# A change to a kernel

A Trainium2 kernel in raw Bass. Each change is traced through the code before it is run; then its result is given, and at the end why.

## The inputs

From the reference program:

~~~python
kernel_name = 'mk_decoder_preln_d1_seqx_r4_f1fa40'
~~~

The reference program's inputs, by name, type and shape:

~~~text
x: float32 [8, 256, 512]
ctx_2048: float32 [8, 256, 512]
mask_Bx1x2048_fk1: float32 [8, 1, 512]
L0_attn_W_qkv: float32 [8192, 512]
L0_attn_W_z: float32 [4096, 512]
L0_attn_W_b: float32 [32, 512]
L0_attn_W_a: float32 [32, 512]
L0_attn_conv_w: float32 [8192, 1, 4]
L0_attn_dt_bias: float32 [32]
L0_attn_A_log: float32 [32]
L0_attn_norm_w: float32 [128]
L0_attn_W_out: float32 [512, 4096]
L0_xattn_Wq: float32 [256, 256]
L0_xattn_bq: float32 [256]
L0_xattn_Wk: float32 [256, 256]
L0_xattn_bk: float32 [256]
L0_xattn_Wv: float32 [256, 256]
L0_xattn_bv: float32 [256]
L0_ffn_W1: float32 [2048, 512]
L0_ffn_W2: float32 [512, 2048]
L0_ffn_W3: float32 [2048, 512]
~~~

## The kernel

This version passes the check below. Parts that the changes do not touch are left out, as marked.

~~~python
from contextlib import ExitStack
import numpy as np
import concourse.bass as bass
from concourse import mybir
F32 = mybir.dt.float32
F32R = mybir.dt.float32r
F16 = mybir.dt.float16
ALU = mybir.AluOpType
ACT = mybir.ActivationFunctionType
AX_X = mybir.AxisListType.X
P = 128
BATCH, SEQ, HID = 8, 256, 512
# ... lines 13 to 15 left out
HK, PV, TAPS = 16, 2, 4
# ... lines 17 to 36 left out
        self.sem, self.n = sem, per_round
# ... lines 38 to 55 left out
    def sem(self, name):
        return self.nc.alloc_semaphore(name)
    def event(self, name, per_round=1):
        return Event(self.sem(name), per_round)
def layernorm_transposed(nc, tag, x_all, cols, xh, xl, load=None):
    with ExitStack() as ctx:
# ... lines 62 to 68 left out
        loaded = m.sem(tag + "loaded")
# ... lines 70 to 79 left out
        if load is not None:
            @block.sync
            def _(sp):
                load(sp, loaded)
        @block.vector
        def _(dve):
            if n_loads:
                dve.wait_ge(loaded, 16 * n_loads)
# ... lines 88 to 116 left out
        def _(act):
            act.preload_act_table_set(LOG_EXP)
            act.wait_ge(mv_done, TILES)
            act.activation(lnv[:, :], mv[:, :, 1], ACT.Ln, bias=cols["ln_eps"]).then_inc(lnv_done, 1)
            act.wait_ge(lnv_done, 1)
            act.activation(rstd[:, :], lnv[:, :], ACT.Exp, scale=-0.5).then_inc(rstd_done, 1)
            for i in range(TILES):
                act.wait_ge(turned, i + 1)
                act.activation(xh[:, :, bass.ds(i * P, P)],
                               bank[i % 4][:, :].rearrange("p (k t) -> p k t", k=KT), ACT.Copy).then_inc(hi_done, 1)
        @block.tensor
        def _(pe):
            def four(r):
                for u in range(4):
# ... lines 131 to 134 left out
                    for k in range(KT):
                        t = pe.transpose(bank[u][:, k * P:(k + 1) * P], xn[u][:, k * P:(k + 1) * P], cols["ident"])
# ... lines 137 to 140 left out
def gates(nc, xh, xl, wab_d, gate_const, cols, beta, decay):
    with ExitStack() as ctx:
# ... lines 143 to 150 left out
        sp = m.sb("gate_sp", [P, TILES, NV])
# ... lines 152 to 155 left out
        loaded, split, product, taken, turned, copied, step, astep = (m.sem(n) for n in (
# ... lines 157 to 160 left out
        def _(sync):
            sync.dma_start(w[:, :, :], wab_d).then_inc(loaded, 16)
        @block.tensor
        def _(pe):
# ... lines 165 to 175 left out
            for i in range(TILES):
                pe.wait_ge(taken, i * P // WIN + 1)
                pe.transpose(bank[i // 8][:, (i % 8) * 2 * NV:(i % 8 + 1) * 2 * NV], gt[:, i * P:(i + 1) * P],
                             cols["ident"][0:2 * NV, 0:2 * NV]).then_inc(turned, 1)
        @block.vector
        def _(dve):
            dve.wait_ge(loaded, 16)
# ... lines 183 to 186 left out
            bias = gate_const[:, 0, :].unsqueeze(1).to_broadcast([P, TILES, NV])
# ... lines 188 to 199 left out
            dve.scalar_tensor_tensor(out=decay[:, :, :], in0=v[:, :, :], scalar=-1.0,
                                     in1=ea[:, :].unsqueeze(1).to_broadcast([P, TILES, NV]),
                                     op0=ALU.mult, op1=ALU.mult).then_inc(step, 1)
        @block.scalar
        def _(act):
            act.preload_act_table_set(LOG_EXP)
            for w in range(NSEC):
                act.wait_ge(product, w + 1)
                act.activation(gt[:, w * WIN:(w + 1) * WIN], wide[w % 2][0:2 * NV, :], ACT.Copy).then_inc(taken, 1)
            for j in range(2):
                act.wait_ge(turned, 8 * (j + 1))
                act.activation(g[:, j * 8:(j + 1) * 8, :], bank[j][:, :].rearrange("p (i h) -> p i h", i=8),
                               ACT.Copy).then_inc(copied, 1)
            act.wait_ge(copied, 2)
            act.activation(eb[:, :, :], g[:, :, 0:NV], ACT.Exp, scale=-1.0).then_inc(astep, 1)
# ... lines 215 to 218 left out
            act.activation(sp[:, :, :], sp[:, :, :], ACT.Ln, bias=cols["one"]).then_inc(astep, 1)
def delta_net(nc, y_all, xh, xl, w_d, conv_w, cols, kmask, lmask, half_mask, mgt, beta, decay):
    with ExitStack() as ctx:
# ... lines 222 to 280 left out
        ident, ident16, ones = cols["ident"], cols["ident16"], cols["ones"]
# ... lines 282 to 316 left out
        def pe_norms(pe, t):
            E["ksq"].wait(pe, t, 0)
            pe.matmul(ms[0][:, :], ones, ksq[:, :], start=True, stop=True).then_inc(E["kssp"].sem, 1)
# ... lines 320 to 332 left out
        def pe_decay(pe, t, q, s):
# ... lines 334 to 340 left out
            pe.matmul(out[:, P:SEQ], ones, z[:, SEQ:TRI], start=False, stop=False, skip_group_check=True)
# ... lines 342 to 351 left out
        def pe_out_norms(pe, s, p, more):
# ... lines 353 to 355 left out
            pe.matmul(ms[p][:, :], ones, osq[p][:, :], start=True, stop=True).then_inc(E["oss"].sem, 1)
# ... lines 357 to 502 left out
        def act_conv(act, t, j):
# ... lines 504 to 510 left out
            act.activation(cin[j % 2][:, :, TAPS - 1:],
                           pj[j % 2][:, :].rearrange("p (b t) -> p b t", b=2), ACT.Copy)\
               .then_inc(E["cin"].sem, 1)
            act.activation(cv[j][:, :], pj[j % 2][:, :], ACT.Copy,
                           scale=conv_t[:, j * TAPS + TAPS - 1:(j + 1) * TAPS])\
               .then_inc(E["c3"].sem, 1)
        def act_gate(act, s, p):
            E["pz"].wait(act, s, p)
            E["sz"].wait_before(act, s)
            act.activation(ez[p][:, :], pj[p][:, :], ACT.Exp, scale=-1.0).then_inc(E["ez"].sem, 1)
            E["g2"].wait_before(act, s)
            act.activation(sz[p][:, :], pj[p][:, :], ACT.Copy).then_inc(E["zc"].sem, 1)
        def act_sigmoid(act, s, p):
# ... lines 524 to 526 left out
            act.activation(ez[p][:, :], ez[p][:, :], ACT.Exp, scale=-1.0).then_inc(E["rz"].sem, 1)
# ... lines 528 to 532 left out
        def act_norms(act, t):
            E["kss"].wait(act, t, 0)
            act.activation(krn[:, :], krn[:, :], ACT.Ln, scale=SS_SCALE).then_inc(E["kln"].sem, 1)
            E["kln"].wait(act, t, 0)
            act.activation(krn[:, :], krn[:, :], ACT.Exp, scale=-0.5, bias=cols["half_ln_scale"])\
               .then_inc(E["krn"].sem, 1)
        def act_out_norms(act, s, p):
            E["oss"].wait(act, s, p)
            act.activation(gat[p][:, :], ms[p][:, :], ACT.Ln, scale=1.0 / P, bias=cols["rms_eps"])\
               .then_inc(E["oln"].sem, 1)
            E["oln"].wait(act, s, p)
            act.activation(gat[p][:, :], gat[p][:, :], ACT.Exp, scale=-0.5).then_inc(E["ors"].sem, 1)
# ... lines 545 to 548 left out
        def act_round_gated(act, s, p):
            E["g2"].wait(act, s, p)
            act.activation(g_hi[p][:, :], gat[p][:, :], ACT.Copy).then_inc(E["ghi"].sem, 1)
        def act_section(act, s, bp, hk, prev, nxt):
# ... lines 553 to 557 left out
            for c in range(2):
                E["vt"].wait(act, s, c)
                act.activation(v_t[:, c, :], pj[c][:, :], ACT.Copy).then_inc(E["vc"].sem, 1)
# ... lines 561 to 563 left out
            for c in range(2):
# ... lines 565 to 567 left out
                act.activation(t_i[c], tu_bank[c][:, :], ACT.Copy).then_inc(E["tc"].sem, 1)
            if nxt:
                act_conv(act, s + 1, KEY)
            for lv in range(1, LEVELS):
                for c in range(2):
                    E["tu"].wait(act, s, 2 * (lv - 1) + c)
                    if lv < LEVELS - 1:
                        act.activation(half_pair(c, lv),
                                       tu_bank[c][:, :].rearrange("p (a n i) -> p a n i", a=2, i=1 << lv), ACT.Copy)\
                           .then_inc(E["tc"].sem, 1)
                    else:
                        act.activation(u_f[:, c, :], tu_bank[c][:, :], ACT.Copy).then_inc(E["uc"].sem, 1)
# ... lines 580 to 584 left out
                if lv == 4:
                    E["vc"].wait(act, s, 0)
                    act.activation(v_r[:, :], v_t[:, 0, :], ACT.Copy).then_inc(E["vr"].sem, 1)
# ... lines 588 to 590 left out
            act.activation(d0[:, :], xp[0][:, :], ACT.Copy).then_inc(E["d0"].sem, 1)
# ... lines 592 to 598 left out
            act.activation(d0[:, :], xp[0][:, :], ACT.Copy).then_inc(E["d0"].sem, 1)
# ... lines 600 to 664 left out
        def dve_a(dve, s):
# ... lines 666 to 672 left out
                                             op0=ALU.mult, op1=ALU.mult).then_inc(E["at"].sem, 1)
            E["at"].wait(dve, s, 7)
            for c, sl in enumerate((slice(0, P), slice(SEQ, TRI))):
                dve.scalar_tensor_tensor(out=by_mat(a_n[:, c, :]), in0=a_t[:, :, sl], scalar=-1.0,
                                         in1=ident.unsqueeze(1).to_broadcast([P, NM, P]), op0=ALU.mult,
                                         op1=ALU.add).then_inc(E["an"].sem, 1)
            for c in range(2):
                E["an"].wait(dve, s, c)
                dve.tensor_tensor(by_mat(u_i[c]), by_mat(a_n[:, c, :]),
                                  lmask[:, :].unsqueeze(1).to_broadcast([P, NM, P]), ALU.mult)\
# ... lines 683 to 689 left out
        def dve_gated(dve, s):
            for p in range(PV):
                E["ors"].wait(dve, s, p)
                dve.scalar_tensor_tensor(out=gat[p][:, :], in0=xp[p][:, :], scalar=cols["norm_w"], in1=gat[p][:, :],
# ... lines 694 to 717 left out
        def dve_section(dve, s, bp, hk, prev, nxt):
# ... lines 719 to 726 left out
            for lv in range(1, LEVELS):
                if lv in (5, 6) and prev:
                    dve_y(dve, s + -1, prev[1], 2 * lv - 9)
                for c in range(2):
# ... lines 731 to 733 left out
                    keep = half_mask[:, lv - 1, :].rearrange("p (n i) -> p n i", i=1 << lv).unsqueeze(1)
                    dve.tensor_tensor(out, of, keep.to_broadcast([P, NM, P >> (lv + 1), 1 << lv]), ALU.mult)\
# ... lines 736 to 812 left out
                    section(eng, Section(hk, bp), bp, hk, prev, nxt)
            prologue(eng)
            head(0, True, False)
            with eng.Fori(1, HK - 1) as hk:
                head(hk, False, False)
            head(HK - 1, False, True)
            epilogue(eng, Section(HK - 1, NSEC - 1), HK - 1)
        def load_weights(sp, hk, first):
            for j in range(PIECES):
                if j >= RING:
                    w_split.wait(sp, hk, 2 * (j - RING) + 1)
                elif not first:
                    w_split.wait(sp, hk - 1, 2 * (j + PIECES - RING) + 1)
                sp.dma_start(w_raw[:, j % RING, :], w_d[hk, j]).then_inc(w_loaded[j % RING].sem, 16)
        @block.sync
        def _(sp):
            load_weights(sp, 0, True)
            with sp.Fori(1, HK) as hk:
                load_weights(sp, hk, False)
        def split_weights(pool, hk, first):
            for j in range(PIECES):
                hi, lo = (w_hi[:, j, :], w_lo[:, j, :]) if j < CHUNKS else (wo_hi[:, j - CHUNKS, :],
                                                                            wo_lo[:, j - CHUNKS, :])
                w_loaded[j % RING].wait(pool, hk, 16 * (j // RING) + 15)
                if not first and j < CHUNKS:
                    E["pj" if j < GATE else "pz"].wait(pool, hk * NSEC - 1, j % 4)
                elif not first:
                    E["y"].wait_before(pool, hk * NSEC)
                raw = w_raw[:, j % RING, :]
                pool.tensor_copy(hi, raw).then_inc(w_split.sem, 1)
                w_split.wait(pool, hk, 2 * j)
                pool.tensor_tensor(lo, raw, hi.bitcast(F32), ALU.subtract).then_inc(w_split.sem, 1)
        @block.gpsimd
        def _(pool):
            for i in range(2):
                pool.memset(cin[i][:, :, 0:TAPS - 1], 0.0).then_inc(pads, 1)
            pool.memset(dec[:, :, 0:1], 1.0).then_inc(pads, 1)
            split_weights(pool, 0, True)
            for x in x_l[0] + x_l[1]:
                pool.tensor_copy(by_mat(x[:, :]), ident16.unsqueeze(1).to_broadcast([P, NM, P])).then_inc(ones_set, 1)
            for hk in range(1, HK):
                split_weights(pool, hk, False)
        @block.scalar
        def _(act):
            act.preload_act_table_set(LOG_EXP)
            run(act, act_prologue, act_section, act_epilogue)
        @block.tensor
        def _(pe):
            run(pe, pe_prologue, pe_section, pe_epilogue)
        @block.vector
        def _(dve):
            run(dve, dve_prologue, dve_section, dve_epilogue)
def row_stats(nc, tag, x_all, cols, mv, rstd):
    with ExitStack() as ctx:
        m = Memory(nc, ctx)
        stats = m.sb(tag + "stats", [P, TILES, 6])
        lnv = m.sb(tag + "lnv", [P, TILES])
        stats_done, mv_done, lnv_done, rstd_done = (m.sem(tag + n) for n in ("stats_done", "mv_done", "lnv_done",
                                                                             "rstd_done"))
        block = ctx.enter_context(nc.Block())
        @block.vector
        def _(dve):
            with dve.Fori(0, TILES) as i:
                dve.bn_stats(stats[:, bass.ds(i, 1), :].rearrange("p a b -> p (a b)"),
                             x_all[:, bass.ds(i, 1), :].rearrange("p a b -> p (a b)")).then_inc(stats_done, 1)
            dve.wait_ge(stats_done, TILES)
            for i in range(TILES):
                dve.bn_aggr(mv[:, i, :], stats[:, i, :]).then_inc(mv_done, 1)
        @block.scalar
        def _(act):
            act.preload_act_table_set(LOG_EXP)
            act.wait_ge(mv_done, TILES)
            act.activation(lnv[:, :], mv[:, :, 1], ACT.Ln, bias=cols["ln_eps"]).then_inc(lnv_done, 1)
            act.wait_ge(lnv_done, 1)
            act.activation(rstd[:, :], lnv[:, :], ACT.Exp, scale=-0.5).then_inc(rstd_done, 1)
            act.wait_ge(rstd_done, 1)
XS, XH, XD = 256, 16, 16
HH = XH // 2
QD = HH // 2
UNITS = 2 * BATCH
# ... lines 893 to 899 stand in the diff
        mv = m.sb("x_mv", [P, TILES, 2])
        rstd = m.sb("x_rstd", [P, TILES])
        row_stats(nc, "x_", x_all, cols, mv, rstd)
        wq, wk, wv = (m.sb(n, [P, 2, XS]) for n in ("wq", "wk", "wv"))
        bqk = m.sb("bqk", [P, 2, 2])
        bv = m.sb("bv", [P, XS])
        sel = m.sb("sel", [4, 2])
        mcol = m.sb("mask_col", [P, BATCH, 4])
        tn = m.sb("target", [P, 2, HID])
        src = m.sb("source", [P, 2, HID])
        mbp = m.sb("mask_prep", [P, HID])
        mbq = m.sb("mask_quarter", [P, HID])
        mr4 = m.sb("mask_rows", [4, HID])
        mval = m.sb("mask_val", [4, 2, HID])
        mhi = m.sb("mask_hi", [4, 2, HID], F32R)
        mst = m.sb("mask_stack", [4, 2, HID], F32R)
        mhi_s = m.sb("mask_hi_sel", [4, 2, HID])
        qk_full = [m.sb(n, [P, HID]) for n in ("q_full", "k_full")]
        qk_hi = [m.sb(n, [P, HID], F32R) for n in ("q_hi", "k_hi")]
        qk_lo = [m.sb(n, [P, HID], F32R) for n in ("q_lo", "k_lo")]
        vsb = m.sb("v_sb", [P, 4, P])
        qs = [m.sb(f"q_stack{i}", [K_ROWS, HH, HID], F32R) for i in range(2)]
        ks = [m.sb(f"k_stack{i}", [K_ROWS, HH, HID], F32R) for i in range(2)]
        vz = [m.sb(f"v_placed{i}", [P, 4, HH, 2 * XD]) for i in range(2)]
        dz = m.sb("ones_placed", [P, 2, 2 * XD])
        RP = 8
        pt = m.sb("probs", [P, RP, HID])
        mx = [m.sb(f"row_max{i}", [P, 8]) for i in range(2)]
        mxh = m.sb("neg_max_hi", [8, P], F32R)
        mxl = m.sb("neg_max_lo", [8, P], F32R)
        num = m.sb("numerators", [P, HID])
        den = m.sb("denominators", [P, HID])
        rd = m.sb("recip_den", [P, HID])
        mbf = m.sb("mask_final", [P, HID])
        parts_d = nc.dram_tensor("qk_parts", [2, 2, 2, P, HID], F32).ap()
        max_d = nc.dram_tensor("row_maxima", [2, 8, P], F32).ap()
        s2 = [m.ps(f"s2_{i}") for i in range(2)]
        s1 = [m.ps(f"s1_{i}") for i in range(2)]
        av_n, av_d = m.ps("av_num"), m.ps("av_den")
        pb, turn = m.ps("prep"), m.ps("turn")
        E = {n: m.event("x_" + n, k) for n, k in dict(
            tn=2, src=32, mb=16, mr4=16, mbq=1, mval=2, mhi=2, mhs=2, mst=2,
# ... lines 942 to 948 stand in the diff
        def batches(eng, start, unit):
            start(eng)
            for f in range(2):
                unit(eng, f, 0, f, True, True)
            with eng.Fori(1, BATCH - 1) as b:
                for f in range(2):
                    unit(eng, b * 2 + f, b, f, True, True)
            for f in range(2):
                unit(eng, (BATCH - 1) * 2 + f, BATCH - 1, f, f == 0, False)
        @block.sync
        def _(sp):
            for dst, key in ((wq[:, :, :], "x_wq"), (wk[:, :, :], "x_wk"), (wv[:, :, :], "x_wv"),
# ... lines 961 to 966 stand in the diff
            def load(b, first):
                if not first:
                    E["pv"].wait(sp, b * 2 - 1, 0)
                    E["full"].wait(sp, b * 2 - 1, 1)
                sp.dma_start(src[:, :, :], a["ctx"][b]).then_inc(E["src"].sem, 32)
                sp.dma_start(mbp[:, :], a["mask"][b].to_broadcast([P, HID])).then_inc(E["mb"].sem, 16)
                sp.dma_start(mr4[:, :], a["mask"][b].to_broadcast([4, HID])).then_inc(E["mr4"].sem, 16)
            def parts(u, f, side):
                E["hi"].wait(sp, u, side)
                sp.dma_start(parts_d[f, side, 0], qk_hi[side][:, :].bitcast(F32)).then_inc(E["sw"].sem, 16)
                E["lo"].wait(sp, u, side)
                sp.dma_start(parts_d[f, side, 1], qk_lo[side][:, :].bitcast(F32)).then_inc(E["sw"].sem, 16)
            def stack(u, b, f, e, before):
                if before is not None:
                    E["s2"].wait(sp, before, 16 * e + 15)
                elif u:
                    E["s1"].wait(sp, 0, 16 * e)
                E["sw"].wait(sp, u, 63)
                done = E["st0"] if e == 0 else E["st1"]
                for r in range(4):
                    for side, dst in ((0, qs[f]), (1, ks[f])):
                        part = (r >> 1) if side == 0 else (r & 1)
                        sp.dma_start(dst[r * XD:(r + 1) * XD, e:HH:2, :].bitcast(F32),
                                     parts_d[f, side, part].rearrange("(j e d) t -> e d j t", e=2, d=XD)[e])\
                            .then_inc(done.sem, 16)
                E["mst"].wait(sp, b, 1)
                for side, dst in ((0, qs[f]), (1, ks[f])):
                    sp.dma_start(dst[R_MASK:R_MASK + 4, e:HH:2, :].bitcast(F32),
                                 mst[:, side, :].bitcast(F32).unsqueeze(1).to_broadcast([4, QD, HID]))\
                        .then_inc(done.sem, 16)
            def unit(sp, u, b, f, has1, has2):
                first = is_first(u)
                if has2 and f == 0:
                    load(b + 1, False)
                if has1:
                    stack(u + 1, b if f == 0 else b + 1, 1 - f, 1, None if first else u - 1)
                if has2:
                    parts(u + 2, f, 0)
                    parts(u + 2, f, 1)
                if f == 0 and not first:
                    mask_final(b)
                if has2:
                    stack(u + 2, b + 1, f, 0, u)
            def mask_final(b):
                if not is_first(b):
                    E["rdm"].wait_before(sp, b * 2)
                sp.dma_start(mbf[:, :], a["mask"][b].to_broadcast([P, HID])).then_inc(E["mbf"].sem, 16)
            def start(sp):
                load(0, True)
                mask_final(0)
                for side in range(2):
                    parts(0, 0, side)
                for e in range(2):
                    stack(0, 0, 0, e, None)
                for side in range(2):
                    parts(1, 1, side)
                stack(1, 0, 1, 0, None)
            batches(sp, start, unit)
        def pe_queries(pe, u, b, f):
            if not is_first(u):
                E["full"].wait(pe, u - 1, 1)
            if not is_first(u) and not is_first(u - 1):
                E["vsb"].wait(pe, u - 1, 0)
            E["tn"].wait(pe, b, 1)
            for k in range(2):
                mm = pe.matmul(pb[:, :], wq[:, k, f * P:(f + 1) * P], tn[:, k, :], start=(k == 0), stop=(k == 1))
            mm.then_inc(E["pq"].sem, 1)
        def pe_keys(pe, u, b, f):
            E["full"].wait(pe, u, 0)
            E["src"].wait(pe, b, 31)
            for k in range(2):
                mm = pe.matmul(pb[:, :], wk[:, k, f * P:(f + 1) * P], src[:, k, :], start=(k == 0), stop=(k == 1))
            mm.then_inc(E["pk"].sem, 1)
        def pe_source_values(pe, f, keys_before):
            E["full"].wait(pe, keys_before, 1)
            for st in range(4):
                for k in range(2):
                    mm = pe.matmul(pb[:, st * P:(st + 1) * P], src[:, k, st * P:(st + 1) * P],
                                   wv[:, k, f * P:(f + 1) * P], start=(st == 0 and k == 0),
                                   stop=(st == 3 and k == 1), skip_group_check=True)
            mm.then_inc(E["pv"].sem, 1)
        def pe_pass1(pe, u, f, n):
# ... lines 1049 to 1057 left out
            pe.matmul(s1[n % 2][:, :], qs[f][0:R_MAX, h, tt * P:(tt + 1) * P], ks[f][0:R_MAX, h, :],
                      start=True, stop=True).then_inc(E["s1"].sem, 1)
        def pe_turn_max(pe, u, g):
# ... lines 1061 to 1065 left out
            pe.transpose(turn[0:8, 0:P], mx[g % 2][:, :], cols["ident"]).then_inc(E["mt"].sem, 1)
        def pe_scores(pe, u, f, n):
# ... lines 1068 to 1074 left out
            pe.matmul(s2[n % 2][:, :], ks[f][:, h, st * P:(st + 1) * P], qs[f][:, h, :],
# ... lines 1076 to 1094 left out
        def pe_start(pe):
            pe.wait_ge(loaded, 16 * 7)
            pe.wait_ge(ones_in, 32)
            pe.wait_ge(zeroed, 5)
# ... lines 1099 to 1130 left out
                    pe_keys(pe, u + 2, b + 1, f)
                if n == 7:
                    pe_turn_max(pe, u, 3)
                elif n in (15, 23, 31) and has1:
                    pe_turn_max(pe, u + 1, n // 8 - 1)
            if not has1:
                pe_numerators(pe, u, f, SETS - 1)
                pe_denominators(pe, u, SETS - 1)
        @block.tensor
        def _(pe):
            batches(pe, pe_start, pe_unit)
        def act_part(act, u, i):
            E["full"].wait(act, u, i)
            E["sw"].wait_before(act, u)
            act.activation(qk_hi[i][:, :], qk_full[i][:, :], ACT.Copy).then_inc(E["hi"].sem, 1)
        def act_max(act, u, g):
            E["mt"].wait(act, u, g)
            if g == 0:
                E["mw"].wait_before(act, u)
            else:
                E["mw"].wait(act, u, 32 * g - 1)
            act.activation(mxh[:, :], turn[0:8, 0:P], ACT.Copy, scale=-1.0).then_inc(E["mxh"].sem, 1)
        def act_max_out(act, u, g):
            E["mxh"].wait(act, u, g)
            E["mxl"].wait(act, u, g)
            if g == 0:
                E["mr"].wait_before(act, u)
            else:
                E["mr"].wait(act, u, 16 * g - 1)
            for i, part in enumerate((mxh, mxl)):
                act.dma_start(max_d[i], part[:, :].bitcast(F32)).then_inc(E["mw"].sem, 16)
        def act_max_in(act, u, f, g):
            E["mw"].wait(act, u, 32 * g + 31)
            h0 = 4 * (g % 2) + g // 2
            act.dma_start(qs[f][R_MAX:R_MAX + 2, h0:h0 + 3:2, :].bitcast(F32),
                          max_d.rearrange("o (h q) t -> o h (q t)", h=2)).then_inc(E["mr"].sem, 16)
        def act_out(act, u):
            E["av"].wait(act, u, SETS - 1)
            E["x"].wait_before(act, u)
            act.activation(num[:, :], av_n[:, :], ACT.Copy).then_inc(E["oc"].sem, 1)
            act.activation(den[:, :], av_d[:, :], ACT.Copy).then_inc(E["oc"].sem, 1)
        def act_start(act):
            for u in range(2):
                for i in range(2):
                    act_part(act, u, i)
            for g in range(3):
                act_max(act, 0, g)
                if g < 2:
                    act_max_out(act, 0, g)
                    act_max_in(act, 0, 0, g)
        def act_unit(act, u, b, f, has1, has2):
            for n in range(STEPS):
                if n == 4 and not is_first(u):
                    act_out(act, u - 1)
                E["s2"].wait(act, u, n)
                if n >= 8 and n % 4 == 0:
                    E["av"].wait(act, u, n // 4 - 2)
                elif n in (0, 4) and not is_first(u):
                    E["av"].wait(act, u - 1, SETS - 2 + n // 4)
                act.activation(pt[:, n % RP, :], s2[n % 2][:, :], ACT.Exp).then_inc(E["ex"].sem, 1)
                if n in (11, 14) and has2:
                    act_part(act, u + 2, n // 14)
                if n == 2:
                    act_max_out(act, u, 2)
                elif n == 5:
                    act_max_in(act, u, f, 2)
                elif n == 7:
                    act_max(act, u, 3)
                elif n == 9:
                    act_max_out(act, u, 3)
                elif n == 12:
                    act_max_in(act, u, f, 3)
                elif n in (15, 23, 31) and has1:
                    act_max(act, u + 1, n // 8 - 1)
                elif n in (17, 25) and has1:
                    act_max_out(act, u + 1, n // 8 - 2)
                elif n in (20, 28) and has1:
                    act_max_in(act, u + 1, 1 - f, n // 8 - 2)
            if not has1:
                act_out(act, u)
# ... lines 1211 to 1216 stand in the diff
            if not first:
                E["pq"].wait(dve, b * 2 - 1, 0)
                E["full"].wait(dve, b * 2 - 1, 0)
            for c in range(2):
                i = b * 2 + c
                dve.tensor_scalar(tn[:, c, :], x_all[:, bass.ds(i, 1), :].rearrange("p a b -> p (a b)"),
                                  mv[:, bass.ds(i, 1), 0], rstd[:, bass.ds(i, 1)], ALU.subtract, ALU.mult)\
                   .then_inc(E["tn"].sem, 1)
            E["mb"].wait(dve, b, 15)
            dve.tensor_scalar(mbq[:, :], mbp[:, :], 0.25, None, ALU.mult).then_inc(E["mbq"].sem, 1)
        def dve_masked(dve, u, b, f, i):
            E[("pq", "pk")[i]].wait(dve, u, 0)
            E["lo"].wait_before(dve, u)
            if i == 0:
                E["mbq"].wait(dve, b, 0)
            dve.scalar_tensor_tensor(out=qk_full[i][:, :], in0=pb[:, :], scalar=bqk[:, i, f:f + 1],
                                     in1=(mbq, mbp)[i][:, :], op0=ALU.add, op1=ALU.mult).then_inc(E["full"].sem, 1)
        def dve_source_values(dve, u, f):
            E["pv"].wait(dve, u, 0)
            E["vz"].wait_before(dve, u)
            dve.tensor_tensor(vsb[:, :, :], pb[:, :].rearrange("p (s d) -> p s d", s=4),
                              bv[:, f * P:(f + 1) * P].unsqueeze(1).to_broadcast([P, 4, P]), ALU.add)\
               .then_inc(E["vsb"].sem, 1)
        def dve_maximum(dve, u, n):
            g, i = n // 8, n % 8
            E["s1"].wait(dve, u, n)
            if i == 0 and g >= 2:
                E["mt"].wait(dve, u, g - 2)
            elif i == 0 and not is_first(u):
                E["mt"].wait(dve, u - 1, g + 2)
            dve.reduce_max(mx[g % 2][:, i:i + 1], s1[n % 2][:, :], AX_X).then_inc(E["rm"].sem, 1)
        def dve_max_rest(dve, u, g):
            E["mxh"].wait(dve, u, g)
            dve.scalar_tensor_tensor(out=mxl[:, :], in0=turn[0:8, 0:P], scalar=-1.0, in1=mxh[:, :].bitcast(F32),
                                     op0=ALU.mult, op1=ALU.subtract).then_inc(E["mxl"].sem, 1)
        def dve_recip(dve, u, i):
            if i == 0:
                E["oc"].wait(dve, u, 1)
                E["x"].wait_before(dve, u)
            sl = slice(i * P, (i + 1) * P)
            dve.reciprocal(rd[:, sl], den[:, sl]).then_inc(E["rd"].sem, 1)
        def dve_start(dve):
            dve_target(dve, 0, True)
            for i in range(2):
                dve_masked(dve, 0, 0, 0, i)
            dve_source_values(dve, 0, 0)
            for i in range(2):
                dve_masked(dve, 1, 0, 1, i)
            for n in range(LEAD):
                dve_maximum(dve, 0, n)
                if n in (10, 18):
                    dve_max_rest(dve, 0, n // 8 - 1)
        def dve_unit(dve, u, b, f, has1, has2):
            for n in range(STEPS):
                ahead = n + LEAD
                if ahead < STEPS:
                    dve_maximum(dve, u, ahead)
                elif has1:
                    dve_maximum(dve, u + 1, ahead - STEPS)
                if n == 1:
                    dve_max_rest(dve, u, 2)
                elif n == 8:
                    dve_max_rest(dve, u, 3)
                elif n in (16, 24) and has1:
                    dve_max_rest(dve, u + 1, n // 8 - 2)
                if n == 2 and has1:
                    dve_source_values(dve, u + 1, 1 - f)
                if n == 4 and has2 and f == 0:
                    dve_target(dve, b + 1, False)
                if 6 <= n <= 9 and not is_first(u):
                    dve_recip(dve, u - 1, n - 6)
                if n in (10, 13) and has2:
                    dve_masked(dve, u + 2, b + 1, f, n // 13)
            if not has1:
                for i in range(4):
                    dve_recip(dve, u, i)
        @block.vector
        def _(dve):
            dve.wait_ge(loaded, 16 * 7)
            batches(dve, dve_start, dve_unit)
        def pool_mask(pool, b, first):
            E["mr4"].wait(pool, b, 15)
            if not first:
                E["st0"].wait_before(pool, b * 2)
                E["st1"].wait_before(pool, b * 2)
            pool.tensor_scalar(mval[:, 0, :], mr4[:, :], -NEG, None, ALU.mult).then_inc(E["mval"].sem, 1)
            pool.tensor_scalar(mval[:, 1, :], mr4[:, :], -1.0, 1.0, ALU.mult, ALU.add).then_inc(E["mval"].sem, 1)
            for i in range(2):
                E["mval"].wait(pool, b, i)
                pool.tensor_copy(mhi[:, i, :], mval[:, i, :]).then_inc(E["mhi"].sem, 1)
            for i in range(2):
                E["mhi"].wait(pool, b, i)
                pool.tensor_scalar(mhi_s[:, i, :], mhi[:, i, :].bitcast(F32), sel[:, i:i + 1], None, ALU.mult)\
                    .then_inc(E["mhs"].sem, 1)
            for i in range(2):
                E["mhs"].wait(pool, b, i)
                pool.tensor_tensor(mst[:, i, :], mval[:, i, :], mhi_s[:, i, :], ALU.subtract)\
                    .then_inc(E["mst"].sem, 1)
        def pool_rest(pool, u, i):
            E["hi"].wait(pool, u, i)
            E["sw"].wait_before(pool, u)
            pool.tensor_tensor(qk_lo[i][:, :], qk_full[i][:, :], qk_hi[i][:, :].bitcast(F32), ALU.subtract)\
                .then_inc(E["lo"].sem, 1)
        def pool_values(pool, u, b, f, before):
            E["vsb"].wait(pool, u, 0)
            if before is not None:
                E["avn"].wait(pool, before, SETS - 1)
            placed = vz[f][:, :, :, :].rearrange("p s (j e) c -> p s j e c", e=2)
            values = vsb[:, :, :].rearrange("p s (j e d) -> p s j e d", e=2, d=XD)
            for e in range(2):
                pool.tensor_tensor(placed[:, :, :, e, XD * e:XD * (e + 1)], values[:, :, :, e, :],
                                   mcol[:, b, :].unsqueeze(2).unsqueeze(3).to_broadcast([P, 4, QD, XD]), ALU.mult)\
                    .then_inc(E["vz"].sem, 1)
        def pool_final(pool, u, b, f):
            E["rd"].wait(pool, u, 3)
            E["mbf"].wait(pool, b, 15)
            pool.tensor_tensor(rd[:, :], rd[:, :], mbf[:, :], ALU.mult).then_inc(E["rdm"].sem, 1)
            E["rdm"].wait(pool, u, 0)
            pool.tensor_tensor(rd[:, :], num[:, :], rd[:, :], ALU.mult).then_inc(E["o"].sem, 1)
            E["o"].wait(pool, u, 0)
# ... lines 1337 to 1342 stand in the diff
            pool.wait_ge(zeroed, 3)
            for e in range(2):
                pool.memset(dz[:, e, XD * e:XD * (e + 1)], 1.0).then_inc(zeroed, 1)
            pool.wait_ge(loaded, 16 * 7)
            pool.wait_ge(zeroed, 5)
            for i in range(2):
                pool_rest(pool, 0, i)
            pool_mask(pool, 0, True)
            pool_values(pool, 0, 0, 0, None)
            for i in range(2):
                pool_rest(pool, 1, i)
            for u in range(UNITS):
                if u < UNITS - 1:
                    pool_values(pool, u + 1, (u + 1) // 2, (u + 1) % 2, u - 1 if u else None)
                if u:
                    pool_final(pool, u - 1, (u - 1) // 2, (u - 1) % 2)
                if u < UNITS - 2:
                    for i in range(2):
                        pool_rest(pool, u + 2, i)
                    if u % 2 == 0:
                        pool_mask(pool, u // 2 + 1, False)
            pool_final(pool, UNITS - 1, BATCH - 1, 1)
FH = 2048
FC = FH // P
FG = 4
def hadamard_weights(nc, a, wd_hi, wd_lo):
    with ExitStack() as ctx:
        m = Memory(nc, ctx)
        had = m.sb("had", [P, P])
        buf = [m.sb(f"had_buf{i}", [P, FC, HID]) for i in range(2)]
        bank = [m.ps(f"had_bank{i}") for i in range(2)]
        loaded = [m.sem(f"had_loaded{i}") for i in range(4)]
        product, copied, step_v, step_p, hi_done, lo_done = (m.sem("had_" + n) for n in (
            "product", "copied", "step_dve", "step_pool", "hi_done", "lo_done"))
        block = ctx.enter_context(nc.Block())
        on_pool = [c for c in range(FC) if c % 3 == 2]
        on_dve = [c for c in range(FC) if c % 3 != 2]
        @block.sync
        def _(sp):
            sp.dma_start(had[:, :], a["consts"][:, 2 * P:3 * P]).then_inc(loaded[0], 16)
            for i in range(4):
                sp.dma_start(buf[0][:, 4 * i:4 * i + 4, :], a["f_w2"][:, 4 * i:4 * i + 4, :]).then_inc(loaded[i], 16)
        @block.tensor
        def _(pe):
            for c in range(FC):
                if c % 4 == 0:
                    pe.wait_ge(loaded[c // 4], 16 if c else 32)
                if c >= 2:
                    pe.wait_ge(copied, c - 1)
                pe.matmul(bank[c % 2][:, :], had[:, :], buf[0][:, c, :], start=True, stop=True).then_inc(product, 1)
        @block.scalar
        def _(act):
            for c in range(FC):
                act.wait_ge(product, c + 1)
                act.activation(buf[1][:, c, :], bank[c % 2][:, :], ACT.Copy, scale=float(np.float32(1 / np.sqrt(FH))))\
                   .then_inc(copied, 1)
            for c in range(FC):
                if c in on_pool:
                    act.wait_ge(step_p, 3 * len(on_pool) + on_pool.index(c) + 1)
                else:
                    act.wait_ge(step_v, 3 * len(on_dve) + on_dve.index(c) + 1)
                act.activation(wd_hi[:, c, :], buf[1][:, c, :], ACT.Copy).then_inc(hi_done, 1)
        def butterflies(eng, mine, step):
            for lv in range(4):
                src, dst = buf[1 - lv % 2], buf[lv % 2]
                if lv:
                    eng.wait_ge(step_v, lv * len(on_dve))
                    eng.wait_ge(step_p, lv * len(on_pool))
                for c in mine:
                    lo = c & ~(1 << lv)
                    if lv == 0:
                        eng.wait_ge(copied, lo + 2)
                    eng.tensor_tensor(dst[:, c, :], src[:, lo, :], src[:, lo | (1 << lv), :],
                                      ALU.subtract if c >> lv & 1 else ALU.add).then_inc(step, 1)
        @block.gpsimd
        def _(pool):
            butterflies(pool, on_pool, step_p)
        @block.vector
        def _(dve):
            butterflies(dve, on_dve, step_v)
# ... lines 1423 to 1427 left out
def feed_forward(nc, x_all, xh, xl, wd_hi, wd_lo, a):
    with ExitStack() as ctx:
# ... lines 1430 to 1518 left out
        def _(act):
            def slices(r):
                for c in range(FG):
# ... lines 1522 to 1532 left out
                    act.activation(h_hi[c % 2][:, :], hid[:, :], ACT.Copy).then_inc(E["hhi"].sem, 1)
# ... lines 1534 to 1560 left out
def build(nc, a):
    with ExitStack() as ctx:
# ... lines 1563 to 1566 left out
        ones = m.sb("ones", [P, P])
        cols = dict(ident=consts[:, 0:P], ones=ones[:, :], ln_eps=small[:, 0:1], rms_eps=small[:, 1:2], one=small[:, 2:3],
                    half_ln_scale=small[:, 3:4], norm_w=small[:, 4:5])
        out_v = a["out"].rearrange("b (c p) d -> p (b c) d", p=P)
        with ExitStack() as attn:
# ... lines 1572 to 1574 left out
            cols.update(ident16=ident16[:, :])
# ... lines 1576 to 1584 left out
            with ExitStack() as c0:
                m0 = Memory(nc, c0)
                lmask32 = m0.sb("lmask32", [P, LEVELS, P])
                loaded, made = m0.sem("const_loaded"), m0.sem("const_made")
                block = c0.enter_context(nc.Block())
                @block.sync
                def _(sp):
                    sp.dma_start(mgt[:, :], a["consts"][:, P:2 * P]).then_inc(loaded, 16)
                    sp.dma_start(consts[:, :], a["consts"][:, 0:P]).then_inc(loaded, 16)
                    sp.dma_start(lmask32[:, :, :], a["lmask"]).then_inc(loaded, 16)
                    sp.dma_start(kmask[:, :, :], a["kmask"]).then_inc(loaded, 16)
                    sp.dma_start(conv_w[:, :], a["conv_w"]).then_inc(loaded, 16)
                    sp.dma_start(gate_const[:, :, :], a["gate_const"]).then_inc(loaded, 16)
                    sp.dma_start(small[:, 4:5], a["norm_w"]).then_inc(loaded, 16)
                    xv = a["x"].rearrange("b (c p) d -> p (b c) d", p=P)
                    for i in range(4):
                        sp.dma_start(y_all[:, 4 * i:4 * i + 4, :], xv[:, 4 * i:4 * i + 4, :]).then_inc(loaded, 16)
                    sp.wait_ge(loaded, 176)
                @block.vector
                def _(dve):
# ... lines 1605 to 1608 left out
                    dve.memset(ones[:, :], 1.0).then_inc(made, 1)
                    dve.wait_ge(loaded, 176)
# ... lines 1611 to 1617 left out
            with nc.cleanup_on_exit():
                layernorm_transposed(nc, "ln1_", y_all, cols, xh, xl)
            gates(nc, xh, xl, a["w_ab"], gate_const, cols, beta, decay)
            delta_net(nc, y_all, xh, xl, a["w_in"], conv_w, cols, kmask, lmask, half_mask, mgt[:, :],
                      beta, decay)
        cross_attention(nc, y_all, cols, a)
        with ExitStack() as ffn:
# ... lines 1625 to 1630 left out
            with ExitStack():
                layernorm_transposed(nc, "ln3_", y_all, cols, xh, xl)
# ... lines 1633 to 1642 left out
def host_layout(i):
# ... lines 1644 to 1648 left out
    strict, upper, full = (r[:, None] < r[None, :]), (r[:, None] <= r[None, :]), np.ones((P, P), bool)
# ... lines 1650 to 1696 left out
~~~

## The check

Each version is built for the chip and then run in the instruction-level simulator with its race detector on. The run must end, and the outputs must be finite and agree with the reference within bounds. A version can fail by a data race, a semaphore race, a deadlock, NaN or inf, wrong values, a read of memory that it has not written, or a refusal by the build. The simulator fills memory that was never written with NaN and refuses most reads of bytes that still belong to an earlier tile. The race detector takes semaphore waits and drains, with what follows from them, as order. Queue order serves between TensorE's matmuls and transposes, except in the row-tile case below; on another engine it does not order a compute instruction's write after an earlier compute instruction's read, whatever the distance. It also counts as data races, when nothing orders them, two engines on one PSUM bank and 32-partition quadrant, reads included; two matmuls from different row tiles of one tiling mode into one bank and quadrant; and two Pool instructions in which different Q7 cores both read or both write the same 16 partitions, the cores being counted from each operand's start partition. A wait on an engine's compute instruction covers its earlier compute instructions. Most reads of SBUF or PSUM bytes last written under another tensor's name are refused, padding included.

## Change 1, to the kernel above

~~~diff
--- before.py
+++ after.py
@@ -893,7 +893,7 @@
 NEG = 1e6
 LEAD = 26
 STEPS, SETS = 4 * HH, HH
-R_MASK, R_MAX, K_ROWS = 4 * XD, 4 * XD + 4, 4 * XD + 6
+R_MASK, R_MAX, K_ROWS = 4 * XD, P - 2, P
 def cross_attention(nc, x_all, cols, a):
     with ExitStack() as ctx:
         m = Memory(nc, ctx)
@@ -942,7 +942,7 @@
             pq=1, pk=1, pv=1, full=2, hi=2, lo=2, vsb=1, vz=2, st0=16 * 10, st1=16 * 10,
             s1=STEPS, rm=STEPS, mt=4, mxh=4, mxl=4, mr=64, mw=128, sw=64, s2=STEPS, ex=STEPS, mbf=16,
             avn=SETS, av=SETS, oc=2, rd=4, rdm=1, o=1, x=1).items()}
-        loaded, zeroed, ones_in = m.sem("x_loaded"), m.sem("x_zeroed"), m.sem("x_ones_in")
+        loaded, zeroed, ones_in, blank, blank_odd = (m.sem("x_" + n) for n in ("loaded", "zeroed", "ones_in", "blank", "blank_odd"))
         block = ctx.enter_context(nc.Block())
         def is_first(u):
             return isinstance(u, int) and u == 0
@@ -961,6 +961,8 @@
                              (bqk[:, :, :], "x_bqk"), (bv[:, :], "x_bv"), (sel[:, :], "x_sel"),
                              (mcol[:, :, :], "mask_col")):
                 sp.dma_start(dst, a[key]).then_inc(loaded, 16)
+            sp.wait_ge(blank, 2)
+            sp.wait_ge(blank_odd, 2)
             for f in range(2):
                 sp.dma_start(ks[f][R_MAX:R_MAX + 2, :, :].bitcast(F32).rearrange("r h (q t) -> r (h q) t", t=P),
                              cols["ones"][0:2, :].unsqueeze(1).to_broadcast([2, HH * 4, P])).then_inc(ones_in, 16)
@@ -1211,6 +1213,10 @@
         @block.scalar
         def _(act):
             act.preload_act_table_set(LOG_EXP)
+            for t in (qs[1], ks[1]):
+                act.activation(t[R_MASK:, :, :].rearrange("p h (q t) -> p (h q) t", t=P),
+                               cols["ones"][R_MASK:, :].unsqueeze(1).to_broadcast([P - R_MASK, HH * 4, P]), ACT.Copy,
+                               scale=0.0).then_inc(blank_odd, 1)
             act.wait_ge(loaded, 16 * 7)
             batches(act, act_start, act_unit)
         def dve_target(dve, b, first):
@@ -1337,6 +1343,9 @@
             pool.tensor_tensor(x_all[:, u, :], x_all[:, u, :], rd[:, :], ALU.add).then_inc(E["x"].sem, 1)
         @block.gpsimd
         def _(pool):
+            for t in (qs[0], ks[0]):
+                pool.memset(t[R_MASK:, :, :].bitcast(F32), 0.0).then_inc(blank, 1)
+            pool.wait_ge(blank, 2)
             for f in range(2):
                 pool.memset(vz[f][:, :, :, :], 0.0).then_inc(zeroed, 1)
             pool.memset(dz[:, :, :], 0.0).then_inc(zeroed, 1)
~~~

### Trace

1. The diff, hunk by hunk.
   - Constants: `R_MAX` goes from 68 to 126 and `K_ROWS` from 70 to 128. `R_MASK` stays 64. The shapes of `qs`, `ks` and every slice using `R_MAX` move.
   - Semaphores: `blank` and `blank_odd` are added.
   - SP: two waits, `blank` ≥ 2 and `blank_odd` ≥ 2, before the `ones_in` loop.
   - ACT: two activations into rows 64..127 of `qs[1]`, `ks[1]`, each incrementing `blank_odd`, before the wait on `loaded`.
   - Pool: two memsets of rows 64..127 of `qs[0]`, `ks[0]`, incrementing `blank`, then a wait for 2, before the `vz` memsets.

2. Layout and space. `qs[i]` is `[K_ROWS, HH, HID]` in F32R, with HH = 8 and HID = 512, so 16384 bytes per partition both before and after. Only the partition count changes, from 70 to 128, and these bytes are reserved on all partitions anyway. There is no growth per partition.
   - Rows 0..63 hold four groups of XD = 16; rows 64..67 hold the mask; rows 68..125 are new padding; rows 126..127 hold the maxima (q) or ones (k).

3. Who writes the padding before a matmul reads it? `pe_pass1` reads `qs[f][0:R_MAX, ...]`, that is rows 0..125, and `pe_scores` reads `[:, h, ...]`, all 128 rows.
   - Rows 68..125 of index 0: `pool.memset(t[R_MASK:, :, :].bitcast(F32), 0.0)`, 64 partitions × 4096 elements.
   - Rows 68..125 of index 1: the ACT copy, output `[64, 32, 128]` after the rearrange (8 × 4 = 32 groups of 128, steps 512 and 128, so h and q merge), input `[64, 32, 128]` broadcast. Both sides are 4096 elements and cover every h and t.
   - All four tensors are covered under their own names, so no byte keeps another tensor's data or NaN.

4. Values. The ACT operation is Copy with `scale=0.0` over ones, giving 0.0. The memset gives 0.0. Each padding row adds 0 × 0 to the score, so both passes keep their sums. In pass 1 the last row is 125, which leaves out the maxima as row 68 was left out before. In pass 2, rows 126 and 127 pair ones with the negated maximum parts. No stale finite number enters.

5. Does PE read before the zeroing? `pe_start` has `pe.wait_ge(ones_in, 32)`. `ones_in` is raised 16 per DMA for f = 0 and 1, so 32 needs both DMAs. SP issues them after `sp.wait_ge(blank, 2)` and `sp.wait_ge(blank_odd, 2)`. The chain memset/activation → SP → DMA completion → PE is complete on semaphores. The read is ordered for both indices.

6. Write after write in the same rows.
   - Ones DMA into `ks[f][126:128]`: issued after both SP waits, hence after the Pool and ACT writes.
   - Mask DMAs into rows 64..67 in `stack`: issued by SP later than the same waits, hence ordered.
   - `parts_d` DMAs go to rows 0..63, disjoint from the zeroing.
   - `act_max_in` writes `qs[f][126:128]` from the ACT queue. For g = 0 of unit 0 it waits on `mw` 31, which needs `mxh`, which needs `mt`, raised by a PE transpose after the waits of `pe_start`; that lies behind `ones_in`, so behind both zeroings. For f = 1 the ACT activation comes before its own DMA, and the same chain orders them without relying on the queue.

7. Can the `act_max_in` DMA now meet a pass-1 read? Pass 1 reads rows 0..125 and the DMA writes 126..127. These are disjoint, as 0..67 and 68..69 were. The waits for pass 2 are on `mr` in lines left out of `pe_scores`; the diff does not alter them, and its bytes carry the same relation to that semaphore.

8. Pool cores. The memset on partitions 64..127 is divided from its start partition, so core 0 takes 64..79, while the following `vz` memset from partition 0 gives those to core 4. Is anything between them? The Trainium skill's GPSIMD page states that consecutive Pool instructions are no barrier between cores and asks for a semaphore wait. `pool.wait_ge(blank, 2)` stands there, and both memsets must complete for the count to be 2. The two new memsets share one mapping, core for core, and write different tensors. Nothing on Pool precedes them in this block, and `row_stats` gives Pool no work. The suspicion is closed by that wait.

9. Semaphores and hang. `blank` gets increments only from Pool, 1 + 1, and its two waiters ask for 2, the full count. `blank_odd` gets 1 + 1 from ACT and one waiter asks for 2. Neither is in a `Fori`. Pool's memsets and ACT's activations wait on nothing, so SP always passes; its seven `loaded` DMAs are issued before the waits. ACT then waits `loaded` ≥ 112, met by those seven. No cycle.
   - The semaphore total over the kernel cannot be formed from the printed lines; two are added.

10. Operand legality. Start partition 64 with 64 partitions is a quadrant boundary for both ACT and Pool, and both write SBUF. Output F32R from an ACT Copy also serves `qk_hi`. The memset's F32 bitcast is the form that the DMAs into these tensors take. The input `cols["ones"][64:, :]` is fp32 SBUF of 128 partitions, filled by DVE's `dve.memset(ones[:, :], 1.0)` in the constants block, earlier blocks away, and the tensor is held by the outer `m`.
   - Matmul K = 126 and K = 128 start at partition 0 and span all four row groups, as did 68 and 70 once rounded past 64. Whether a row tile changes is therefore answered: both passes stay on the full array, so no two row tiles meet in a bank.
   - ACT and PE touch no PSUM in the new lines.

11. Weighing. No step leaves a fault. The riskiest new access is the Pool memset on partitions 64..127 next to the full-height `vz` memset, closed by `pool.wait_ge(blank, 2)`; next is PE's read of the padding, closed by SP's two waits ahead of `ones_in`. The remaining doubt is the unseen semaphore total and the unprinted matmul waits. The forecast is that the version passes.

Verdict before the run: it passes the check (chance of passing: 88 in 100).

### Result

The version passed the check. It also gave the right result on a Trainium2 chip.

## Why change 1 passed

A near version failed with a data race:

~~~text
RaceCondition: Serialization hazard (Pool instruction with Q7 core 0 writing SBUF partitions 64-79 then Pool instruction with Q7 core 4 writing SBUF partitions 64-79): the earlier instruction is Pool instruction #278 and engine Pool is only synchronized with Pool instructions through #276 when the current instruction issues; two Q7 cores both reading, or both writing, the same 16 SBUF partitions at the same time can corrupt data and hang the Pool engine (seen on trn2 hardware). Make the Pool engine wait for the earlier instruction's completion before it issues the current one.
Earlier instruction:
[cut]
~~~

From that version to this one:

~~~diff
--- before.py
+++ after.py
@@ -943,5 +943,5 @@
             s1=STEPS, rm=STEPS, mt=4, mxh=4, mxl=4, mr=64, mw=128, sw=64, s2=STEPS, ex=STEPS, mbf=16,
             avn=SETS, av=SETS, oc=2, rd=4, rdm=1, o=1, x=1).items()}
-        loaded, zeroed, ones_in, blank = (m.sem("x_" + n) for n in ("loaded", "zeroed", "ones_in", "blank"))
+        loaded, zeroed, ones_in, blank, blank_odd = (m.sem("x_" + n) for n in ("loaded", "zeroed", "ones_in", "blank", "blank_odd"))
         block = ctx.enter_context(nc.Block())
         def is_first(u):
@@ -962,5 +962,6 @@
                              (mcol[:, :, :], "mask_col")):
                 sp.dma_start(dst, a[key]).then_inc(loaded, 16)
-            sp.wait_ge(blank, 4)
+            sp.wait_ge(blank, 2)
+            sp.wait_ge(blank_odd, 2)
             for f in range(2):
                 sp.dma_start(ks[f][R_MAX:R_MAX + 2, :, :].bitcast(F32).rearrange("r h (q t) -> r (h q) t", t=P),
@@ -1216,5 +1217,5 @@
                 act.activation(t[R_MASK:, :, :].rearrange("p h (q t) -> p (h q) t", t=P),
                                cols["ones"][R_MASK:, :].unsqueeze(1).to_broadcast([P - R_MASK, HH * 4, P]), ACT.Copy,
-                               scale=0.0).then_inc(blank, 1)
+                               scale=0.0).then_inc(blank_odd, 1)
             act.wait_ge(loaded, 16 * 7)
             batches(act, act_start, act_unit)
@@ -1345,4 +1346,5 @@
             for t in (qs[0], ks[0]):
                 pool.memset(t[R_MASK:, :, :].bitcast(F32), 0.0).then_inc(blank, 1)
+            pool.wait_ge(blank, 2)
             for f in range(2):
                 pool.memset(vz[f][:, :, :, :], 0.0).then_inc(zeroed, 1)
~~~

The place where this could most easily have broken is on Pool. The new memsets write `t[R_MASK:, :, :]`, a 64-partition operand that starts at partition 64. Right after them comes `pool.memset(vz[f][:, :, :, :], 0.0)`, which starts at partition 0.

The Q7 cores are counted from each operand's start partition. So core 0 writes partitions 64-79 in the first and core 4 writes them in the second. The tensors differ, yet the check counts this as a race. The rule comes from the check's text and the message, which adds that it was seen on trn2 hardware.

`pool.wait_ge(blank, 2)` keeps it right. Pool alone raises `blank` here, once per memset, so 2 means that both are complete.

The near version lacked that wait. Its message names core 0, then core 4, writing 64-79, with Pool synchronized only through #276 when #278 is the earlier instruction. It prints no operands; the pair is likely the last `qs`/`ks` memset and a `vz` memset.

In that version ACT also raised `blank`, so a count of 2 could have come from ACT's increments. Moving these to `blank_odd` makes the count of 2 mean Pool's own memsets, and SP waits for both semaphores before the ones DMAs.

The trace in hindsight. The forecast was right. Step 8 decided it: it found core 0 against core 4 on partitions 64..79 and closed it with `pool.wait_ge(blank, 2)`, the line the near version lacked. Step 9 recounted holds: two increments on each semaphore, and seven `loaded` DMAs giving 112.

Step 10 stands: the old row counts 68 and 70 exceed 64, as 126 and 128 do, and all of these operands start at partition 0.

Steps 7 and 11 leaned on left-out waits in `pe_scores` and on an unseen semaphore total. The pass settles both for the check; the chip run gave the right result.

To carry over. When a change adds a Pool instruction whose operand starts at a partition other than 0 beside one that starts at 0, map the Q7 cores from each start and, where different cores both read or both write the same 16 partitions, look for a drain between them or a Pool wait on a count that cannot be met before the earlier Pool instructions are complete.
